# A change to a kernel

A Trainium2 kernel in raw Bass. Each change is traced through the code before it is run; then its result is given, and at the end why.

## The inputs

From the reference program:

~~~python
kernel_name = 'mk_flamingo_gated_d4_seqx_r4_3e9163'
~~~

The reference program's inputs, by name, type and shape:

~~~text
x: float32 [4, 512, 256]
ctx_1024: float32 [4, 64, 256]
mask_BxSxS2_bk1: bool [4, 512, 64]
mask_BxS_ik1: int32 [4, 512]
g_xattn: float32 [4]
g_ffn: float32 [4]
L0_xattn_Wq: float32 [256, 1024]
L0_xattn_Wk: float32 [256, 1024]
L0_xattn_Wv: float32 [256, 1024]
L0_xattn_Wo: float32 [1024, 256]
L0_xattn_bo: float32 [256]
L0_ffn_clip_x: float32 [1]
L0_ffn_clip_down: float32 [1]
L0_ffn_w_gate: float32 [704, 256]
L0_ffn_w_up: float32 [704, 256]
L0_ffn_w_down: float32 [256, 704]
L1_xattn_Wq: float32 [256, 256]
L1_xattn_bq: float32 [256]
L1_xattn_Wk: float32 [256, 256]
L1_xattn_bk: float32 [256]
L1_xattn_Wv: float32 [256, 256]
L1_xattn_bv: float32 [256]
L1_ffn_gate_w: float32 [8, 256]
L1_ffn_lb_bias: float32 [8]
L1_ffn_w1: float32 [8, 256, 256]
L1_ffn_w2: float32 [8, 256, 256]
L1_ffn_cfc: float32 [256, 256]
L1_ffn_cproj: float32 [256, 256]
L2_xattn_Wq: float32 [256, 256]
L2_xattn_bq: float32 [256]
L2_xattn_Wk: float32 [256, 256]
L2_xattn_bk: float32 [256]
L2_xattn_Wv: float32 [256, 256]
L2_xattn_bv: float32 [256]
L2_xattn_Wfc: float32 [256, 256]
L2_xattn_bfc: float32 [256]
L2_ffn_w_gate: float32 [256, 8]
L2_ffn_w_expert: float32 [256, 256]
L2_ffn_b_expert: float32 [256]
L3_xattn_ln_l_w: float32 [256]
L3_xattn_ln_l_b: float32 [256]
L3_xattn_ln_c_w: float32 [256]
L3_xattn_ln_c_b: float32 [256]
L3_xattn_Wq: float32 [256, 1024]
L3_xattn_Wkv: float32 [256, 2048]
L3_xattn_Wo: float32 [1024, 256]
L3_xattn_bo: float32 [256]
L3_ffn_router_w: float32 [256, 8]
L3_ffn_w1: float32 [8, 256, 256]
L3_ffn_w2: float32 [8, 256, 256]
L3_ffn_shared_gate_up: float32 [256, 512]
L3_ffn_shared_down: float32 [256, 256]
L3_ffn_shared_gate_w: float32 [256, 1]
~~~

## The kernel

This version passes the check below. Parts that the changes do not touch are left out, as marked.

~~~python
from contextlib import ExitStack
import numpy as np
import concourse.bass as bass
from concourse import mybir
ALU = mybir.AluOpType
ACT = mybir.ActivationFunctionType
AX = mybir.AxisListType
F32 = mybir.dt.float32
F32R = mybir.dt.float32r
BF16 = mybir.dt.bfloat16
U32 = mybir.dt.uint32
I32 = mybir.dt.int32
U8 = mybir.dt.uint8
I8 = mybir.dt.int8
P = 128
D = 256
KD = D // P
NB, S = 4, 512
TB = S // P
NT = NB * TB
C = 64
NC_ = NB * C
H, DH = 16, 64
# ... lines 24 to 39 left out
PRE = {"pt": [2 + 2 + 4, 17 - 2, 2, 0, 2, -2, 0, 0], "sh": [20, 6, 0, 0, 0, 0, 0, 0],
# ... lines 41 to 43 left out
def start_of(pipe, stage):
    return sum(PRE[pipe][s] + NB * PER[pipe][s] for s in range(stage))
def wq_fills(stage):
    return start_of("pt", stage) + (2 if stage == 0 else 0)
class Block:
# ... lines 49 to 52 left out
    def fill(self, pipe, stage, k=0):
        first = start_of(pipe, stage) + PRE[pipe][stage] + k
        return self.scaled(PER[pipe][stage], first), (first + self.u * PER[pipe][stage]) % 2
def layers_kernel(nc, I, out):
    ctx = ExitStack()
    with ctx:
# ... lines 59 to 66 left out
        mask = sb("mask", [P, NT, C], U8)
        work = sb("work", [P, 4096])
        with nc.sbuf_tensor("xnT", [P, 2, KD, S], F32) as xnT, nc.sbuf_tensor("area1", [P, 16384], F32) as area1, nc.sbuf_tensor("area2", [P, 12288], F32) as area2, \
                nc.sbuf_tensor("area3", [P, 9216], F32) as area3:
# ... lines 71 to 109 left out
        mx = sb("mx", [P, 2, H])
        sm = sb("sm", [P, 2, H])
        rsm = sb("rsm", [P, 2, H])
# ... lines 113 to 139 left out
        pt = [ctx.enter_context(nc.psum_tensor(f"pt{i}", [P, 512], F32)) for i in range(2)]
        sh = [ctx.enter_context(nc.psum_tensor(f"sh{i}", [P, 1024], F32)) for i in range(2)]
        ob = [ctx.enter_context(nc.psum_tensor(f"ob{i}", [P, 512], F32)) for i in range(2)]
        gu = [(sh[0][:, 0:512], sh[0][:, 512:1024]), (sh[1][:, 0:512], sh[1][:, 512:1024]),
              (ob[0][:, :], ob[1][:, :]), (pt[0][:, :], pt[1][:, :])]
# ... lines 145 to 150 stand in the diff
        keysA = area1[:, 0:8192]
        key_lo = [wA[:, k, :] for k in range(KD)]
        key_hi = [kh[:, :], hidR[:, :, :, :].rearrange("p a b c -> p (a b c)")]
        xhi = [wB[:, 1, 2816:3840].rearrange("p (k t) -> p k t", k=KD),
# ... lines 155 to 157 left out
        kT16 = work[:, 0:2048]
        vD16 = area2[:, 8192:12288].rearrange("p (m b j c) -> p m b j c", m=MI, b=NB, j=2)
        wqT16 = work[:, 2048:4096]
# ... lines 161 to 169 left out
        xqi = work[:, 0:2048].bitcast(BF16)
        x8 = area1[:, 0:1024].bitcast(I8)
        back_y = work[:, :].rearrange("p (i c) -> p i c", i=2)[:, :, 1536:2048]
# ... lines 173 to 203 left out
        sorted_x = work[:, 0:8 * ROW].rearrange("p (i q c) -> p i q c", i=4, q=2)
        hpair = [work[:, 2064 + i * 512:2576 + i * 512] for i in range(2)]
        wide = [work[:, 3088 + i * 320:3408 + i * 320].rearrange("p (j e) -> p j e", e=NE) for i in range(2)]
        ej, valid, dump, rowi, woff, back_to = (work[:, 3728 + i * NJ:3728 + (i + 1) * NJ] for i in range(6))
        rowi, woff, back_to = rowi.bitcast(I32), woff.bitcast(I32), back_to.bitcast(U32)
        back_row = work[:, 3968:4048].rearrange("p (r j) -> p r j", r=2)
        per_e = work[:, 4048:4080].rearrange("p (r e) -> p r e", r=4)
        upto = wide[1][:, NE:2 * NE, :]
        sgw = work[:, 4080:4096]
        ypair = [xn[:, i % 2 * 512:(i % 2 + 1) * 512] for i in range(NPAIR - 2)] + [work[:, i * 512:(i + 1) * 512] for i in range(2)]
# ... lines 214 to 225 left out
        T7 = [area3[:, 8192:9216].rearrange("p (k t) -> p k t", k=KD), shid[1].rearrange("p (k t) -> p k t", k=KD),
              xnT[:, start_of("ln", 6) % 2 ^ 1], xnT[:, start_of("ln", 6) % 2]]
# ... lines 228 to 231 left out
        def xn_tiles(stage, b):
            nxt, u = (stage, b.u + 1) if b.u + 1 < NB else (stage + 1, 0)
            if nxt in row_parts:
                return lambda j: xn_rows(nxt, u)[:, j, 0:D]
            return lambda j: xn[:, j * D:(j + 1) * D]
# ... lines 237 to 247 left out
        pt_full, pt_moved = sem("pt_full"), sem("pt_moved")
        sh_full, sh_taken = sem("sh_full"), sem("sh_taken")
        sh_half = sem("sh_half")
        o_full, o_added = sem("o_full"), sem("o_added")
        ln_var, ln_rstd, ln_done = sem("ln_var"), sem("ln_rstd"), sem("ln_done")
        c_var, c_rstd, c_done = sem("c_var"), sem("c_rstd"), sem("c_done")
        shifted = [sem(f"shifted{s}") for s in range(8)]
# ... lines 255 to 284 left out
        gu_full, gu_half = map(sem, "gu_full gu_half".split())
        gu_out, gu_mul, hall_zero = map(sem, "gu_out gu_mul hall_zero".split())
# ... lines 287 to 289 left out
        def T1_fill(stage, k):
            return start_of("pt", stage) if k == 0 else straight[k - 1].fill("pt", stage, 1)[0]
# ... lines 292 to 341 left out
        straight = [Block(u) for u in range(NB)]
# ... lines 343 to 347 left out
        def _(sp):
# ... lines 349 to 387 left out
            sp.wait_ge(sh_taken, FOLDED0)
# ... lines 389 to 395 left out
            sp.wait_ge(sh_taken, start_of("sh", 1))
# ... lines 397 to 436 left out
            sp.wait_ge(sh_taken, start_of("sh", 7))
# ... lines 438 to 446 left out
        def _(pool):
# ... lines 448 to 482 left out
            def split_x(u):
# ... lines 484 to 486 left out
                pool.tensor_tensor(xlo[:, u % 2], xnT[:, u % 2], xhi[u % 2].bitcast(F32), ALU.subtract).then_inc(x_split, 1)
            pool.wait_ge(sh_taken, FOLDED0)
# ... lines 489 to 514 left out
            def gate_times_up(b):
                for r, f in enumerate(BY_POOL):
                    h = hall[:, f, bass.ds(b.scaled(S), S)]
                    pool.wait_ge(gu_out, b.scaled(2, 2 + r + 1))
# ... lines 519 to 575 left out
            def x6_rest(u):
                par = x6_par(u)
# ... lines 578 to 603 left out
        def _(pe):
# ... lines 605 to 607 left out
            def sh_slot(n):
                if not isinstance(n, int) or n >= 2:
                    pe.wait_ge(sh_taken, n - 1)
# ... lines 611 to 613 left out
            def transposes(n, slot, pieces, idn=None, cast=None, waited=False):
                if not waited:
                    pt_slot(n)
                for (r, c0, c1), src in pieces:
                    dst = pt[slot][:, :] if cast is None else pt[slot][:, :].bitcast(cast)
                    mm = pe.transpose(dst[0:r, c0:c1], src, (idn or ident)[0:src.shape[0], 0:src.shape[0]])
                mm.then_inc(pt_full, 1)
            def norm_T(stage, b, k0):
                pe.wait_ge(ln_done, b.fill("ln", stage)[0] + 1)
# ... lines 623 to 626 left out
            def first_norm_T(n0, count):
                pe.wait_ge(ln_done, count)
# ... lines 629 to 639 left out
            def T0(u):
                pe.wait_ge(ln_done, u + 1)
# ... lines 642 to 683 left out
            def fold16(stage, cT_, in_k, in_v, in_q, in_o, loads):
                n0 = start_of("sh", stage)
# ... lines 686 to 705 left out
                pe.wait_ge(sh_taken, n0 + 4)
# ... lines 707 to 718 left out
                pe.wait_ge(sh_taken, SCORES0)
# ... lines 720 to 732 left out
            def attend16(stage):
                def route(names):
                    for name in names:
                        if name[0] == "norm6" or name[0] == "norm7":
                            kind, u, k = name
                            pe.wait_ge(ln_done, ln7[kind, u] + 1)
# ... lines 739 to 745 left out
                if stage == 6:
                    pe.wait_ge(sh_taken, start_of("sh", 6) + PRE["sh"][6])
# ... lines 748 to 752 left out
                else:
                    pe.wait_ge(sh_taken, FOLDED0)
                for b in straight:
                    for j in range(TB):
# ... lines 757 to 762 left out
                        for half in range(2):
                            n = prob_fill(stage, t, half)
                            transposes(n, n % 2, [((P, q * P, (q + 1) * P),
                                                   prob[j % 2][:, (4 * half + q) * P:(4 * half + q + 1) * P]) for q in range(4)])
# ... lines 767 to 780 left out
            def fold_units(first, last):
# ... lines 782 to 811 left out
                for u in range(max(first, KEYS6), last, 2):
                    m = (u - KEYS6) // 2
                    if m == 0:
                        pe.wait_ge(sh_taken, start_of("sh", 5))
# ... lines 816 to 821 left out
                                           wqT6[r, m * D + k * P:m * D + (k + 1) * P],
                                           kT6[r, m * NC_:(m + 1) * NC_], start=True, stop=True)
                            if k == KD - 1:
                                mm.then_inc(f_full, 1)
# ... lines 826 to 831 stand in the diff
                    for q in which if stage == 2 else ():
                        weight_T(fill1(2, b.u, 3 + q), nat12[4 * b.u + q])
                def scores(b):
                    n, slot = b.fill("sh", stage)
                    if stage == 4:
                        slot = 0
                        pe.wait_ge(sh_taken, n)
                    else:
                        sh_slot(n)
                    for j in range(TB):
                        at = b.u // 2 * 2 * C
                        mm = product(sh[slot][:, j * 2 * C:(j + 1) * 2 * C],
# ... lines 844 to 869 stand in the diff
                        pe.wait_ge(in_wexp, 48)
                        for g in range(2):
                            weight_T(fill1(2, b.u, 1 + g), natc[:, g * 512:(g + 1) * 512])
# ... lines 873 to 876 left out
                    for pair in range(2):
                        m, oslot = b.fill("o", stage, pair)
                        o_slot(m)
                        for q in range(2):
                            j = 2 * pair + q
                            mm = pe.matmul(ob[oslot][:, q * D:(q + 1) * D],
                                           probT[0:C, (b.u % 2) * S + j * P:(b.u % 2) * S + (j + 1) * P],
                                           Vf[0:C, b.u * D:(b.u + 1) * D], start=True, stop=True)
                        mm.then_inc(o_full, 1)
# ... lines 886 to 891 stand in the diff
            def norm_T3(u):
                pe.wait_ge(ln_done, straight[u - 1].fill("ln", 3)[0] + 1)
                for k in range(KD):
# ... lines 895 to 908 left out
            def fold1(stage, part, wq, wk, wv, fc=None):
                n = start_of("sh", 1) + PRE["sh"][1] - 6 + (0 if stage == 2 else 3)
                kT, Vt = folds[stage].kT, folds[stage].Vt
                sh_slot(n + part)
                if part == 0:
                    cc = [ctxT[:, k, :] for k in range(KD)]
                    for m in range(KD):
                        mm = product(sh[n % 2][:, m * NC_:(m + 1) * NC_], chunks(wk, m), cc)
                    if fc is not None:
                        for m in range(KD):
                            mm = product(sh[n % 2][:, 512 + m * NC_:512 + (m + 1) * NC_], chunks(wv, m), cc)
                if part == 1:
                    if fc is not None:
                        pe.wait_ge(sh_taken, n + 1)
                    for b in range(NB):
                        lhs = ([ctxT[:, k, b * C:(b + 1) * C] for k in range(KD)] if fc is None else
                               [Vt[:, k * NC_ + b * C:k * NC_ + (b + 1) * C] for k in range(KD)])
                        mm = product(sh[(n + 1) % 2][0:C, b * D:(b + 1) * D], lhs, chunks(wv if fc is None else fc))
                if part == 2:
                    pe.wait_ge(sh_taken, n + 1)
                    pe.wait_ge(bias_made, stage // 2)
                    for m in range(KD):
                        mm = product(sh[n % 2][:, m * NC_:(m + 1) * NC_], chunks(wq, m),
                                     [kT[:, k * NC_:(k + 1) * NC_] for k in range(KD)])
                    mm = product(sh[n % 2][:, 512:512 + NC_], [folds[stage].bq[:, k * P:(k + 1) * P] for k in range(KD)],
                                 [kT[:, k * NC_:(k + 1) * NC_] for k in range(KD)])
                mm.then_inc(sh_full, 1)
# ... lines 936 to 966 left out
            def moe(stage, r, width):
# ... lines 968 to 980 left out
                def shared_back(b):
                    w = cprojT if stage == 3 else down
                    pe.wait_ge(sh_taken, b.fill("sh", stage, PER["sh"][stage] - 1)[0] + 1)
# ... lines 984 to 992 left out
                if stage == 7:
                    pe.wait_ge(in_s7, 32)
                    shared_up(straight[0])
                    for k in range(KD):
                        n = fill7["norm7", 3, k]
                        pe.wait_ge(ln_done, ln7["norm7", 3] + 1)
# ... lines 999 to 1061 left out
                for i in range(NPAIR + 3):
                    if i < NPAIR:
                        x_T(i)
                    if i == 1:
                        if stage == 7:
                            shared_back(straight[EARLY])
                        pe.wait_ge(sh_taken, straight[EARLY].fill("sh", stage, PER["sh"][stage] - 1)[0] + 1)
# ... lines 1069 to 1138 left out
            def gate_up(b):
                for f in range(NFQ):
# ... lines 1141 to 1143 left out
                    if last in BY_POOL:
                        pe.wait_ge(gu_out, b.scaled(2, BY_POOL.index(last) + 1 + (0 if behind else 2)))
                    else:
                        pe.wait_ge(gu_half, b.scaled(4, BY_DVE.index(last) + 1 + (0 if behind else 4)))
                    for w, wT in ((0, wgT), (1, wuT)):
                        mm = product(gu[(b.u * NFQ + f) % 4][w], [wT[:, k, f * P:(f + 1) * P] for k in range(KD)],
                                     [xqT[:, k, bass.ds(b.scaled(S), S)] for k in range(KD)])
# ... lines 1151 to 1158 stand in the diff
            def back(b):
                pe.wait_ge(hq_ready, b.u + 1)
                for pair in range(2):
                    n, slot = b.fill("o", 1, pair)
                    o_slot(n)
                    for q in range(2):
                        j = 2 * pair + q
                        for f in range(NFQ):
                            r = RFQ if f == NFQ - 1 else P
                            mm = pe.matmul(ob[slot][:, q * D:(q + 1) * D],
# ... lines 1169 to 1177 stand in the diff
            fold1(2, 2, *w2)
            back(straight[1])
            for q in range(3):
                weight_T(n2 + 1 + q, w1h[4 + q])
            back(straight[2])
            pe.wait_ge(pt_moved, n2 + 4)
            fold1(4, 0, *w4)
# ... lines 1185 to 1190 stand in the diff
            attend1(4)
            pe.wait_ge(pt_moved, start_of("pt", 5) + PRE["pt"][5])
            pe.wait_ge(bias_split, 3)
            for b in straight:
# ... lines 1195 to 1220 left out
        def _(act):
            def full(n):
                act.wait_ge(pt_full, n + 1)
            def move(n, slot, dst, r=P, cols_=512, cast=None):
                full(n)
                src = pt[slot][:, :] if cast is None else pt[slot][:, :].bitcast(cast)
                act.copy(dst, src[0:r, 0:cols_]).then_inc(pt_moved, 1)
            def norm_move(stage, b, k0, to_stage=None):
                par = b.fill("ln", stage)[1]
                for k in range(KD):
                    n, slot = b.fill("pt", stage, k0 + k)
                    full(n)
                    if (to_stage or stage) == 6:
                        act.activation(xnT[:, par, k, :], pt[slot][:, :], ACT.Identity, bias=cols[:, 12 + k:13 + k],
                                       scale=cols[:, 10 + k:11 + k]).then_inc(pt_moved, 1)
                    else:
                        act.copy(xnT[:, par, k, :], pt[slot][:, :]).then_inc(pt_moved, 1)
            def first_norm_move(n0, par):
                for k in range(KD):
                    move(n0 + k, (n0 + k) % 2, xnT[:, par, k, :])
            def exps0(i, first, last):
                act.wait_ge(shifted[0], 2 * i + (2 if last > H // 2 else 1))
                for h in range(first, last):
                    p = prob[i % 2][:, h * C:(h + 1) * C]
                    a = act.activation(p, p, ACT.Exp, bias=mx[:, i % 2, h:h + 1], accum_out=sm[:, i % 2, h:h + 1])
                if last == H:
                    a.then_inc(exped[0], 1)
            def fold16(stage):
                n0 = start_of("sh", stage)
                for e in range(4):
                    act.wait_ge(sh_full, n0 + e + 1)
                    src = sh[(n0 + e) % 2][:, 0:512]
                    if e < 2:
                        act.activation(kT16[:, e * 1024:e * 1024 + 512], src, ACT.Copy, scale=DH ** -0.5).then_inc(sh_half, 1)
# ... lines 1255 to 1260 left out
                for f in range(4):
                    move(p0 + f, (p0 + f) % 2, wqT16[:, f * 512:(f + 1) * 512])
                for m in range(MI):
                    n = n0 + 4 + m
                    act.wait_ge(sh_full, n + 1)
                    act.copy(keysA.rearrange("p (kb h c) -> p kb h c", kb=KD * NB, h=H)[:, :, 2 * m, :],
                             sh[n % 2][:, 0:512].rearrange("p (kb c) -> p kb c", c=C)).then_inc(sh_half, 1)
                act.wait_ge(in_small, 16 * 24)
                act.activation(gates[:, :], gates[:, :], ACT.Tanh)
                act.activation(clips[:, :], clips[:, :], ACT.Tanh, scale=0.5)
# ... lines 1271 to 1275 left out
                for m in range(MI):
# ... lines 1277 to 1281 left out
                    else:
                        act.activation(dst, sh[n % 2][:, 0:512], ACT.Identity, bias=0.0,
                                       scale=gates[:, stage // 2:stage // 2 + 1]).then_inc(sh_half, 1)
# ... lines 1285 to 1288 left out
            def attend0():
                for b in straight:
                    for j in range(TB):
                        i = b.u * TB + j
                        for half in range(2):
                            n = prob_fill(0, i, half)
                            move(n, n % 2, probT[:, half * 512:(half + 1) * 512])
# ... lines 1296 to 1301 left out
            def attend6():
                def exps(i):
                    act.wait_ge(sh_taken, Block(i // TB).fill("sh", 6, i % TB)[0] + 1)
                    act.activation(prob[i % 2], prob[i % 2], ACT.Exp).then_inc(exped[6], 1)
# ... lines 1306 to 1308 left out
                def x6_upper(u):
                    act.drain()
                    act.copy(xhi6[u % 2], xnT[:, x6_par(u)]).then_inc(x6_hi, 1)
# ... lines 1312 to 1315 left out
                exps(0)
# ... lines 1317 to 1320 left out
                for b in straight:
                    for j in range(TB):
# ... lines 1323 to 1325 left out
                        if i + 1 < NT:
                            exps(i + 1)
                        if j != 1:
                            route_moves(ahead.get(i, ()))
                        for half in range(2):
                            n = prob_fill(6, i, half)
                            move(n, n % 2, probT[:, half * 512:(half + 1) * 512])
# ... lines 1333 to 1345 left out
            def route_moves(names):
                for name in names:
                    n = fill7[name]
                    if name[0] == "norm6":
                        kind, u, k = name
                        full(n)
                        act.activation(xnT[:, ln7[kind, u] % 2 if u < 3 else (ln7["norm6", 1]) % 2, k, :], pt[n % 2][:, :], ACT.Identity,
                                       bias=cols[:, 12 + k:13 + k], scale=cols[:, 10 + k:11 + k]).then_inc(pt_moved, 1)
                    elif name[0] == "norm7":
                        move(n, n % 2, T7[name[1]][:, name[2], :])
                    elif name[0] == "logits":
# ... lines 1357 to 1361 left out
                        act.activation(th[:, :, NE:NE + 1], src[:, :, NE:NE + 1], ACT.Tanh, scale=0.5).then_inc(pt_moved, 1)
                    else:
                        move(n, n % 2, cnt[:, :], cols_=(TB + 1) * NE)
            def router_exp(u):
                act.wait_ge(router_in, 4 + u + 1)
                act.activation(ws[:, :, :], ws[:, :, :], ACT.Exp).then_inc(router_act, 1)
            def fold_moves(first, last):
                for u in range(first, last):
# ... lines 1370 to 1375 left out
                    if u < 4:
                        a = act.activation(kT6[:, u * 512:(u + 1) * 512], src, ACT.Copy, scale=DH ** -0.5)
# ... lines 1378 to 1383 left out
                    elif u < KEYS6:
                        a = act.activation(valsO[:, (u - 12) * 512:(u - 11) * 512], src, ACT.Identity, bias=0.0,
                                           scale=gates[:, 3:4])
                    else:
                        h = u - KEYS6
                        src = sh[h // 2 % 2][:, (h % 2) * 512:(h % 2 + 1) * 512]
# ... lines 1390 to 1402 stand in the diff
                        g = 4 * b.u + q
                        if g >= 2:
                            act.wait_ge(wt_lo, g - 1)
                        n = fill1(2, b.u, 3 + q)
# ... lines 1407 to 1434 stand in the diff
                        norm_move3(1)
                    weights(b, (2, 3))
            def logits_move3(u):
# ... lines 1438 to 1443 left out
                act.activation(th[:, :, 0:NE], src, ACT.Tanh, scale=0.5).then_inc(pt_moved, 1)
            def counts_move3(u):
                n = fill3["counts", u]
                move(n, n % 2, cnt[:, :], cols_=(TB + 1) * NE)
            def norm_move3(u):
                for k in range(KD):
                    n = fill3["T", u, k]
                    move(n, n % 2, xnT[:, straight[u - 1].fill("ln", 3)[1], k, :])
            def moe(stage, width):
                def shared_act(b, parts=range(PER["sh"][stage])):
                    for f in parts:
                        n, slot = b.fill("sh", stage, f)
                        act.wait_ge(sh_full, n + 1)
                        if stage == 3:
                            act.activation(shid[b.u % 2], sh[slot][:, :], ACT.Relu)
                            act.drain()
                            act.activation(shid[b.u % 2], shid[b.u % 2], ACT.Square).then_inc(sh_taken, 1)
                        else:
                            if b.u == 0:
                                act.activation(hpair[f], sh[slot][:, 0:S], ACT.Tanh, scale=0.5).then_inc(gate_act, 1)
# ... lines 1464 to 1520 left out
            for k in range(KD):
                a = act.activation(ctxnT[:, k, :], pt[1][:, k * NC_:(k + 1) * NC_], ACT.Identity,
                                   bias=cols2[:, 2 + k:3 + k], scale=cols2[:, k:k + 1])
# ... lines 1524 to 1527 left out
            for w, wT in ((0, wgT), (1, wuT)):
                for k in range(KD):
                    move(n, n % 2, wT[:, k, 0:FQ], cols_=FQ, cast=BF16)
                    n += 1
            move(n, n % 2, wdT[:, 0:4, :].rearrange("p f d -> p (f d)"), cols_=4 * D, cast=BF16)
# ... lines 1533 to 1537 left out
            move(n, n % 2, sdb, cols_=D)
# ... lines 1539 to 1558 left out
            def gate_silu(b):
                for f in range(NFQ):
# ... lines 1561 to 1563 left out
                    if (f - 4) % NFQ in BY_POOL:
                        act.wait_ge(gu_mul, b.scaled(2, BY_POOL.index((f - 4) % NFQ) + 1 + (0 if f < 4 else 2)))
                    act.activation(gate_t[slot][0:r, :], gu[slot][0][0:r, :], ACT.Silu,
                                   scale=qw[0:r, 0, f:f + 1]).then_inc(act_done[1], 1)
                    if f in BY_POOL:
                        act.activation(hall[:, f, bass.ds(b.scaled(S), S)], gu[slot][1], ACT.Copy,
                                       scale=qw[:, 2, f:f + 1]).then_inc(gu_out, 1)
# ... lines 1571 to 1577 left out
            def fold1(stage, part):
                m = start_of("sh", 1) + PRE["sh"][1] - 6 + (0 if stage == 2 else 3) + part
                F = folds[stage]
                bk = cols[:, 2:4] if stage == 2 else cols[:, 6:8]
                act.wait_ge(sh_full, m + 1)
                act.wait_ge(sh_taken, m)
                src = sh[m % 2]
                if part == 0:
                    for k in range(KD):
                        a = act.activation(F.kT[:, k * NC_:(k + 1) * NC_], src[:, k * NC_:(k + 1) * NC_], ACT.Identity,
                                           bias=bk[:, k:k + 1])
                    if stage == 4:
                        for k in range(KD):
                            a = act.activation(F.Vt[:, k * NC_:(k + 1) * NC_], src[:, 512 + k * NC_:512 + (k + 1) * NC_],
                                               ACT.Identity, bias=cols[:, 8 + k:9 + k])
                else:
                    act.activation(F.A, src[:, 0:512], ACT.Copy, scale=-D ** -0.5)
# ... lines 1595 to 1602 stand in the diff
            fold1(2, 2)
            for q in range(3):
                move(n + 1 + q, (n + 1 + q) % 2, fold4.wT[q])
# ... lines 1606 to 1611 stand in the diff
            attend1(4)
            for b in straight:
                n, slot = b.fill("pt", 5, 0)
                full(n)
                act.copy(lg[:, :, 0:NE], pt[slot][:, 0:TB * NE].rearrange("p (j e) -> p j e", j=TB)).then_inc(pt_moved, 1)
                act.wait_ge(router_in, b.u + 1)
                act.activation(ws[:, :, :], ws[:, :, :], ACT.Exp).then_inc(router_act, 1)
# ... lines 1619 to 1621 left out
                move(n, slot, cnt[:, :], cols_=(TB + 1) * NE)
# ... lines 1623 to 1626 left out
            for (u, j, w), mat in scale_mats.items():
                a = act.activation(mat, ident[:, :], ACT.Copy, scale=wK[:, u * TB + j, w:w + 1])
# ... lines 1629 to 1634 left out
        def _(dve):
# ... lines 1636 to 1662 left out
            def norm_next(stage, b, free):
                nxt = Wrapped(b)
                dve.wait_ge(ln_rstd, b.scaled(1, stage * NB + 2))
                dve.wait_ge(pt_full, free)
                apply_norm(xn_tiles(stage, b) if b.i is None else xn_tile, lambda j: x[:, tiles_of(nxt, j, D)], nxt,
                           TB).then_inc(ln_done, 1)
            def xn_free(stage, b, k):
                per = PER["pt"][stage]
                if b.i is None and b.u == 0:
                    return start_of("pt", stage) + min(PRE["pt"][stage], 0)
                return b.scaled(per, start_of("pt", stage) + PRE["pt"][stage] - per + k + 1)
# ... lines 1674 to 1684 left out
            def fold16(stage, bias, between={}):
                n0 = start_of("sh", stage)
# ... lines 1687 to 1693 left out
                for e in range(4):
                    dve.wait_ge(sh_full, n0 + e + 1)
                    dve.wait_ge(sh_half, half0 + e + 1)
                    src = sh[(n0 + e) % 2][:, 512:1024]
                    if e < 2:
                        dve.tensor_scalar(kT16[:, e * 1024 + 512:e * 1024 + 1024], src, DH ** -0.5, None,
                                          ALU.mult).then_inc(sh_taken, 1)
                    else:
# ... lines 1702 to 1704 left out
                        ins.then_inc(sh_taken, 1)
                    between.get(e, nothing)()
                for m in range(MI):
# ... lines 1708 to 1710 left out
                    dve.tensor_copy(keysA.rearrange("p (kb h c) -> p kb h c", kb=KD * NB, h=H)[:, :, 2 * m + 1, :],
                                    sh[n % 2][:, 512:1024].rearrange("p (kb c) -> p kb c", c=C)).then_inc(sh_taken, 1)
# ... lines 1713 to 1715 left out
                for m in range(MI):
# ... lines 1717 to 1720 left out
                    if m == 0:
# ... lines 1722 to 1726 left out
                        dve.tensor_scalar(v, v, g, None, ALU.mult).then_inc(sh_taken, 1)
                    else:
                        dve.tensor_scalar(v[:, 512:1024], sh[n % 2][:, 512:1024], g, None, ALU.mult).then_inc(sh_taken, 1)
# ... lines 1730 to 1740 left out
            def shift0(i):
                n, slot = score_fill(0, i // TB, i % TB)
                for c in range(2):
# ... lines 1744 to 1748 left out
                    if c == 1:
                        ins.then_inc(sh_taken, 1)
                    dve.drain()
                    dve.tensor_reduce(mx[:, i % 2, c * H // 2:(c + 1) * H // 2], heads(p), AX.X, ALU.max,
                                      negate=True).then_inc(shifted[0], 1)
            def normalise0(i):
# ... lines 1755 to 1758 left out
                dve.tensor_tensor(heads(p), heads(p), over_keys(rsm[:, i % 2, :]), ALU.mult).then_inc(prob_ready[0], 1)
            def norm0(u):
# ... lines 1761 to 1766 left out
                ins.then_inc(ln_done, 1)
# ... lines 1768 to 1808 left out
            def attend6():
                def shift(i):
                    b, j = Block(i // TB), i % TB
                    n, slot = b.fill("sh", 6, j)
                    dve.wait_ge(sh_full, n + 1)
                    dve.tensor_scalar(prob[i % 2], sh[slot][:, :], -11.0, 11.0, ALU.max, ALU.min).then_inc(sh_taken, 1)
                def normalise(i):
                    p = prob[i % 2]
                    dve.wait_ge(exped[6], i + 1)
                    dve.tensor_reduce(sm[:, i % 2, :], heads(p), AX.X, ALU.add)
                    dve.drain()
                    dve.reciprocal(rsm[:, i % 2, :], sm[:, i % 2, :])
                    dve.drain()
                    dve.tensor_tensor(heads(p), heads(p), over_keys(rsm[:, i % 2, :]), ALU.mult).then_inc(prob_ready[6], 1)
                def norm6(u):
# ... lines 1824 to 1830 left out
                    ins.then_inc(ln_done, 1)
# ... lines 1832 to 1846 left out
                shift(0)
                normalise(0)
                for b in straight:
                    for j in range(TB):
                        i = b.u * TB + j
                        if i + 1 < NT:
                            shift(i + 1)
# ... lines 1854 to 1857 left out
                                norm_stats(pb)
                        if i + 1 < NT:
                            normalise(i + 1)
# ... lines 1861 to 1872 stand in the diff
                    if stage == 4:
# ... lines 1874 to 1906 stand in the diff
                    weigh(3, straight[0])
                    place(3, straight[0], fill3["counts", 0])
                finish(straight[-1])
            def norm3(u):
                dve.wait_ge(ln_rstd, 3 * NB + u + 1)
                dve.wait_ge(pt_full, straight[1].fill("pt", 2, 6)[0] + 1)
                apply_norm(lambda j: xn_rows(3, u)[:, j, 0:D], lambda j: x[:, (u * TB + j) * D:(u * TB + j + 1) * D],
                           straight[u], TB).then_inc(ln_done, 1)
# ... lines 1915 to 1919 left out
            def fold_values(stage):
                n = start_of("sh", 1) + PRE["sh"][1] - 6 + (1 if stage == 2 else 4)
                V = folds[stage].V
                dve.wait_ge(sh_full, n + 1)
                dve.wait_ge(sh_taken, n)
                bias = (bv1 if stage == 2 else bfc2)[0:C, :].unsqueeze(1).broadcast_to([C, 2, D])
                for h in range(2):
                    dve.tensor_tensor(V[0:C, h * 512:(h + 1) * 512].rearrange("p (b d) -> p b d", b=2),
                                      sh[n % 2][0:C, h * 512:(h + 1) * 512].rearrange("p (b d) -> p b d", b=2),
                                      bias, ALU.add)
                dve.drain()
                dve.tensor_scalar(V[0:C, :], V[0:C, :], gates[0:C, stage // 2:stage // 2 + 1], None, ALU.mult).then_inc(sh_taken, 1)
# ... lines 1932 to 1953 left out
            def softmax_probs(acts):
                dve.wait_ge(router_act, acts)
                dve.tensor_reduce(sr[:, 0, :], ws[:, :, :], AX.X, ALU.add)
                dve.drain()
                dve.reciprocal(sr[:, 1, :], sr[:, 0, :])
# ... lines 1959 to 1980 left out
            def norm7(u):
# ... lines 1982 to 1984 left out
                apply_norm(lambda j: xn_rows(7, u)[:, j, 0:D], lambda j: x[:, (u * TB + j) * D:(u * TB + j + 1) * D],
                           Block(u), TB).then_inc(ln_done, 1)
            def weigh(stage, b):
# ... lines 1988 to 1992 left out
                if stage == 3:
# ... lines 1994 to 1998 left out
                    dve.tensor_reduce(sr[:, 0, :], lb[:, :, :], AX.X, ALU.add)
                    dve.tensor_reduce(sr[:, 1, :], ws[:, :, :], AX.X, ALU.add)
# ... lines 2001 to 2038 left out
            def combine(stage, b):
                for h in range(2):
                    dve.wait_ge(y_in[2 * b.u + h], 16 if stage == 3 else 32)
                    for w in range(2):
                        dve.drain()
                        for j in (2 * h, 2 * h + 1):
                            if stage == 7 and j in last_sums[b.u][1]:
                                continue
                            ins = dve.scalar_tensor_tensor(xt(b, j), y_of[b.u][:, j * 2 * D + w * D:j * 2 * D + (w + 1) * D],
                                                           wK[:, b.u * TB + j, w:w + 1], xt(b, j), ALU.mult, ALU.add)
                ins.then_inc(combined[stage], 1)
                if stage == 3:
                    norm_stats(b)
                    if b.u == 0:
                        norm_next(stage, straight[-1], xn_free(stage, straight[-1], 3))
            def moe(stage):
                gate = gates[:, 5:6] if stage == 3 else gates[:, 7:8]
                def shared_hidden(b):
                    for f in range(2):
# ... lines 2058 to 2063 left out
                        dve.tensor_tensor(shid[b.u % 2][:, f * S:(f + 1) * S], sh[slot][:, S:2 * S], r,
                                          ALU.mult).then_inc(sh_taken, 1)
# ... lines 2066 to 2198 left out
            def first_norm():
                dve.wait_ge(ln_rstd, 1)
                dve.wait_ge(pt_full, 2)
                apply_norm(xn_tile, lambda j: xt(straight[0], j), straight[0], TB).then_inc(ln_done, 1)
# ... lines 2203 to 2215 left out
            def weight_scales():
# ... lines 2217 to 2222 left out
                dve.reciprocal(qd[:, 1, :], qd[:, 0, :]).then_inc(q_inv, 1)
# ... lines 2224 to 2241 left out
            dve.tensor_reduce(qs[:, 0:1], xmm[:, :, :].rearrange("p k t -> p (k t)"), AX.X, ALU.max,
                              apply_absolute_value=True).then_inc(q_amax, 1)
            def scale_of(k):
                dve.wait_ge(q_top, k + 1)
                dve.tensor_reduce(qs[:, 2 + k:3 + k], ob[0][:, 0:P], AX.X, ALU.max)
# ... lines 2247 to 2252 left out
                dve.reciprocal(qs[:, 6 + k:7 + k], qs[:, 4 + k:5 + k])
# ... lines 2254 to 2269 left out
            dve.memset(hmax[:, :], 0.0).then_inc(gu_out, 2)
# ... lines 2271 to 2273 left out
            dve.memset(wuT[:, :, FQ:NFQ * P], 0.0).then_inc(gu_half, 4)
            xq_move(3)
            dve.wait_ge(hall_zero, 1)
            with dve.Fori(0, NB // 2) as i:
                def magnitude(n):
                    b, f = Block(n // NFQ, i), n % NFQ
                    done = sum(g <= f + 1 for g in BY_DVE)
                    dve.wait_ge(gu_half, b.scaled(4, 4 + done))
                    if f in BY_POOL or f + 1 in BY_POOL:
                        dve.wait_ge(gu_mul, b.scaled(2, 2 + sum(g <= f + 1 for g in BY_POOL)))
                    dve.tensor_reduce(hmax[:, bass.ds(b.scaled(NFQ, f), 2)], hall[:, f:f + 2, bass.ds(b.scaled(S), S)], AX.X,
                                      ALU.max, apply_absolute_value=True)
                for n in range(2 * NFQ):
                    b, f = Block(n // NFQ, i), n % NFQ
                    r = RFQ if f == NFQ - 1 else P
                    if f in BY_DVE:
                        dve.wait_ge(act_done[1], b.scaled(NFQ, f + 1))
                        dve.scalar_tensor_tensor(hall[0:r, f, bass.ds(b.scaled(S), S)], gu[n % 4][1][0:r, :],
                                                 qw[0:r, 2, f:f + 1], gate_t[n % 4][0:r, :],
                                                 ALU.mult, ALU.mult).then_inc(gu_half, 1)
# ... lines 2294 to 2297 left out
            dve.tensor_reduce(qs[:, 1:2], hmax[:, :], AX.X, ALU.max).then_inc(q_amax, 1)
# ... lines 2299 to 2324 left out
            norm_stats(straight[0])
            back(straight[1])
            norm_stats(straight[1])
            norm_next(1, straight[-1], start_of("pt", 2) - 6)
# ... lines 2329 to 2334 stand in the diff
            moe(3)
            attend1(4)
            dve.memset(base[:, :], 0.0)
            def route5(b):
                norm_next(5, b, xn_free(5, b, 2))
# ... lines 2340 to 2344 left out
                dve.tensor_reduce(sr[:, 3, :], ws[:, :, :], AX.X, ALU.max)
# ... lines 2346 to 2352 left out
                dve.tensor_reduce(sr[:, 0, :], c3, AX.X, ALU.add)
# ... lines 2354 to 2391 left out
~~~

## The check

Each version is built for the chip and then run in the instruction-level simulator with its race detector on. The run must end, and the outputs must be finite and agree with the reference within bounds. A version can fail by a data race, a semaphore race, a deadlock, NaN or inf, wrong values, a read of memory that it has not written, or a refusal by the build. The simulator fills memory that was never written with NaN and refuses most reads of bytes that still belong to an earlier tile.

## Change 1, to the kernel above

~~~diff
--- before.py
+++ after.py
@@ -145,6 +145,8 @@
         xin = work[:, 0:2 * D]
         prob = [work[:, i * 1024:(i + 1) * 1024] for i in range(2)]
         probT = work[:, 2048:3072]
+        prob1 = [work[:, i % 2 * 1024 + i // 2 * TB * C:i % 2 * 1024 + (i // 2 + 1) * TB * C] for i in range(NB)]
+        mx1, sm1, rsm1 = ([a[:, 0, i * TB:(i + 1) * TB] for i in range(NB)] for a in (mx, sm, rsm))
         BY_POOL, BY_DVE = (1, 4), (0, 2, 3, 5)
         gate_t = [work[:, i * S:(i + 1) * S] for i in range(4)]
         hq = [work[:, i * 2048:i * 2048 + NFQ * S // 2].bitcast(BF16) for i in range(2)]
@@ -826,6 +828,12 @@
             def weight_T(n, src):
                 transposes(n, n % 2, [((P, k * D + e * P, k * D + (e + 1) * P), src[:, e * D + k * P:e * D + (k + 1) * P])
                                       for k in range(KD) for e in range(KD)])
+            def norm_T1(stage, b):
+                pe.wait_ge(ln_done, b.fill("ln", stage)[0] + 1)
+                tile, n0 = xn_tiles(stage, b), T1_fill(stage, b.u)
+                for k in range(KD):
+                    transposes(n0 + k, (n0 + k) % 2,
+                               [((P, j * P, (j + 1) * P), tile(j)[:, k * P:(k + 1) * P]) for j in range(TB)])
             def attend1(stage):
                 A, Vf = folds[stage].A, folds[stage].V
                 def weights(b, which):
@@ -844,26 +852,26 @@
                                      [T(stage, b)[:, k, j * P:(j + 1) * P] for k in range(KD)],
                                      [A[:, k * NC_ + at:k * NC_ + at + 2 * C] for k in range(KD)])
                     mm.then_inc(sh_full, 1)
-                def norm_T1(b):
-                    pe.wait_ge(ln_done, b.fill("ln", stage)[0] + 1)
-                    tile, n0 = xn_tiles(stage, b), T1_fill(stage, b.u)
-                    for k in range(KD):
-                        transposes(n0 + k, (n0 + k) % 2,
-                                   [((P, j * P, (j + 1) * P), tile(j)[:, k * P:(k + 1) * P]) for j in range(TB)])
-                pe.wait_ge(sh_taken, start_of("sh", stage) + PRE["sh"][stage])
-                pe.wait_ge(pt_moved, start_of("pt", stage))
-                scores(straight[0])
-                norm_T1(straight[0])
                 if stage == 4:
+                    pe.wait_ge(sh_taken, start_of("sh", stage) + PRE["sh"][stage])
+                    pe.wait_ge(pt_moved, start_of("pt", stage))
+                    scores(straight[0])
+                    norm_T1(stage, straight[0])
                     fold_units(12, 14)
+                else:
+                    pe.wait_ge(pt_moved, start_of("pt", stage))
+                    scores(straight[0])
+                    pe.wait_ge(pt_moved, T1_fill(stage, 0) + 2)
+                    scores(straight[1])
                 for b in straight:
                     pe.wait_ge(exped[stage], b.u + 1)
                     n = fill1(stage, b.u, 0)
-                    transposes(n, n % 2, [((C, j * P, (j + 1) * P), prob[b.u % 2][:, j * C:(j + 1) * C]) for j in range(TB)])
+                    transposes(n, n % 2, [((C, j * P, (j + 1) * P), prob1[b.u][:, j * C:(j + 1) * C]) for j in range(TB)])
                     if b.u + 1 < NB:
-                        pe.wait_ge(pt_moved, T1_fill(stage, b.u) + 2)
-                        scores(straight[b.u + 1])
-                        norm_T1(straight[b.u + 1])
+                        if stage == 4:
+                            pe.wait_ge(pt_moved, T1_fill(stage, b.u) + 2)
+                            scores(straight[b.u + 1])
+                        norm_T1(stage, straight[b.u + 1])
                     elif stage == 2:
                         pe.wait_ge(pt_moved, T1_fill(2, NB - 1) + 2)
                         logits3(0)
@@ -886,6 +894,9 @@
                     if stage == 2 and b.u == NB - 1:
                         counts(3, straight[0], fill3["counts", 0])
                         norm_T3(1)
+                    if stage == 2 and b.u + 2 < NB:
+                        pe.wait_ge(pt_moved, T1_fill(stage, b.u + 1) + 2)
+                        scores(straight[b.u + 2])
                     weights(b, (2, 3))
                     if stage == 4:
                         fold_units(16 + 3 * b.u, 17 + 3 * b.u)
@@ -1151,8 +1162,6 @@
                     mm.then_inc(gu_full, 1)
             blocks_of(pe, gate_up)
             pe.wait_ge(in_c, 16 * 9)
-            pe.wait_ge(gu_half, 4 + NB * len(BY_DVE))
-            pe.wait_ge(gu_out, 2 + NB * len(BY_POOL))
             n2 = start_of("pt", 2) - 6
             w2 = (fold2.wT[0], w1h[1], w1h[2])
             w4 = (w1h[3], *fold4.wT)
@@ -1169,9 +1178,12 @@
                                            hq[b.u % 2][0:r, f * S + j * P:f * S + (j + 1) * P],
                                            wdT[0:r, f, :], start=(f == 0), stop=(f == NFQ - 1))
                     mm.then_inc(o_full, 1)
+            pe.wait_ge(gu_half, 4 + NB * len(BY_DVE) - 2)
+            fold1(2, 0, *w2)
+            pe.wait_ge(gu_half, 4 + NB * len(BY_DVE))
+            pe.wait_ge(gu_out, 2 + NB * len(BY_POOL))
             weight_T(n2, w1h[0])
             largest(1)
-            fold1(2, 0, *w2)
             fold1(2, 1, *w2)
             back(straight[0])
             pe.wait_ge(pt_moved, n2 + 1)
@@ -1185,6 +1197,7 @@
             back(straight[3])
             first_norm_T(n2 + 4, start_of("ln", 2))
             fold1(4, 1, *w4)
+            norm_T1(2, straight[0])
             fold1(4, 2, *w4)
             attend1(2)
             moe(3, 0, NE)
@@ -1390,13 +1403,17 @@
                         a = act.copy(keysA.rearrange("p (kb h c) -> p kb h c", kb=KD * NB, h=H)[:, :, h, :],
                                      src.rearrange("p (kb c) -> p kb c", c=C))
                     a.then_inc(f_taken, 1)
+            def norm_move1(stage, b):
+                par, n0 = b.fill("ln", stage)[1], T1_fill(stage, b.u)
+                for k in range(KD):
+                    move(n0 + k, (n0 + k) % 2, xnT[:, par, k, :])
             def attend1(stage):
                 def exps(u):
                     act.wait_ge(shifted[stage], u + 1)
                     for j in range(TB):
-                        p = prob[u % 2][:, j * C:(j + 1) * C]
-                        a = act.activation(p, p, ACT.Exp, bias=mx[:, u % 2, j:j + 1], scale=-1.0,
-                                           accum_out=sm[:, u % 2, j:j + 1])
+                        p = prob1[u][:, j * C:(j + 1) * C]
+                        a = act.activation(p, p, ACT.Exp, bias=mx1[u][:, j:j + 1], scale=-1.0,
+                                           accum_out=sm1[u][:, j:j + 1])
                     a.then_inc(exped[stage], 1)
                 def weights(b, which):
                     for q in which if stage == 2 else ():
@@ -1407,28 +1424,26 @@
                         full(n)
                         act.copy(split2[g][0], pt[n % 2][:, :])
                         act.copy(moved_T[g % 2], pt[n % 2][:, :]).then_inc(pt_moved, 1)
-                def norm_move1(b):
-                    par, n0 = b.fill("ln", stage)[1], T1_fill(stage, b.u)
-                    for k in range(KD):
-                        move(n0 + k, (n0 + k) % 2, xnT[:, par, k, :])
                 exps(0)
-                norm_move1(straight[0])
                 if stage == 4:
+                    norm_move1(stage, straight[0])
                     fold_moves(12, 14)
                 for b in straight:
                     n = fill1(stage, b.u, 0)
                     move(n, n % 2, probT[0:C, (b.u % 2) * S:(b.u % 2) * S + S], r=C)
                     if b.u + 1 < NB:
-                        norm_move1(straight[b.u + 1])
+                        norm_move1(stage, straight[b.u + 1])
+                        if stage == 2:
+                            exps(b.u + 1)
                     elif stage == 2:
                         logits_move3(0)
                         for g, dst in enumerate((cfcT, cprojT)):
                             n = fill1(2, b.u, 1 + g)
                             move(n, n % 2, dst)
                     weights(b, (0, 1))
-                    if b.u + 1 < NB:
-                        exps(b.u + 1)
                     if stage == 4:
+                        if b.u + 1 < NB:
+                            exps(b.u + 1)
                         fold_moves(14 + 3 * b.u, 17 + 3 * b.u)
                     if stage == 2 and b.u == NB - 1:
                         counts_move3(0)
@@ -1595,8 +1610,8 @@
                     a = act.activation(F.cb, src[:, 512:512 + NC_], ACT.Copy, scale=-D ** -0.5)
                 a.then_inc(sh_taken, 1)
             act.wait_ge(in_small, 16 * 24)
+            fold1(2, 0)
             move(n, n % 2, fold2.wT[0])
-            fold1(2, 0)
             h_integers(0)
             h_integers(1)
             h_integers(2)
@@ -1606,6 +1621,7 @@
             h_integers(3)
             fold1(4, 0)
             first_norm_move(start_of("pt", 2) - 2, (start_of("ln", 2) - 1) % 2)
+            norm_move1(2, straight[0])
             fold1(4, 2)
             attend1(2)
             moe(3, NE)
@@ -1861,12 +1877,15 @@
                         route(i)
                 add(straight[-1], 6, TB - 1, [TB - 1])
                 norm_stats(straight[-1])
+            def norm1(stage, b):
+                n0 = T1_fill(stage, b.u)
+                norm_next(stage, b, n0 if b.u == 0 else T1_fill(stage, b.u - 1) + 2)
             def attend1(stage):
                 def shift(b):
                     n, slot = b.fill("sh", stage)
                     slot = 0 if stage == 4 else slot
                     dve.wait_ge(sh_full, n + 1)
-                    p = prob[b.u % 2][:, 0:TB * C].rearrange("p (j c) -> p j c", j=TB)
+                    p = prob1[b.u].rearrange("p (j c) -> p j c", j=TB)
                     cb = folds[stage].cb[:, b.u * C:(b.u + 1) * C]
                     dve.tensor_tensor(p, sh[slot][:, 0:TB * 2 * C].rearrange("p (j b c) -> p j b c", j=TB, b=2)[:, :, b.u % 2, :],
                                       cb.unsqueeze(1).broadcast_to([P, TB, C]), ALU.add).then_inc(sh_taken, 1)
@@ -1874,33 +1893,41 @@
                         dve.drain()
                         dve.tensor_tensor(p, p, over_keys(rowf[:, b.u * TB:(b.u + 1) * TB], TB), ALU.mult)
                     dve.drain()
-                    dve.tensor_reduce(mx[:, b.u % 2, 0:TB], p, AX.X, ALU.min).then_inc(shifted[stage], 1)
+                    dve.tensor_reduce(mx1[b.u], p, AX.X, ALU.min).then_inc(shifted[stage], 1)
                 def finish(b):
-                    r = rsm[:, b.u % 2, 0:TB]
+                    r = rsm1[b.u]
                     dve.wait_ge(exped[stage], b.u + 1)
-                    dve.reciprocal(r, sm[:, b.u % 2, 0:TB])
+                    dve.reciprocal(r, sm1[b.u])
                     dve.drain()
                     for pair in range(2):
                         add(b, stage, pair, [2 * pair, 2 * pair + 1], lambda j: r[:, j:j + 1])
                     norm_stats(b)
-                def norm1(b):
-                    n0 = T1_fill(stage, b.u)
-                    norm_next(stage, b, n0 if b.u == 0 else T1_fill(stage, b.u - 1) + 2)
                 if stage == 2:
                     start_routing()
-                shift(straight[0])
-                norm1(straight[0])
-                for b in straight:
-                    if b.u == 2:
-                        finish(straight[1])
-                    if b.u + 1 < NB:
-                        norm1(straight[b.u + 1])
-                    if b.u == 0 and stage == 4:
-                        combine(3, straight[-1])
-                    if b.u in (1, 3):
-                        finish(straight[b.u - 1])
-                    if b.u + 1 < NB:
-                        shift(straight[b.u + 1])
+                    shift(straight[0])
+                    norm1(stage, straight[1])
+                    shift(straight[1])
+                    norm1(stage, straight[2])
+                    finish(straight[0])
+                    shift(straight[2])
+                    norm1(stage, straight[3])
+                    finish(straight[1])
+                    shift(straight[3])
+                    finish(straight[2])
+                else:
+                    shift(straight[0])
+                    norm1(stage, straight[0])
+                    for b in straight:
+                        if b.u == 2:
+                            finish(straight[1])
+                        if b.u + 1 < NB:
+                            norm1(stage, straight[b.u + 1])
+                        if b.u == 0:
+                            combine(3, straight[-1])
+                        if b.u in (1, 3):
+                            finish(straight[b.u - 1])
+                        if b.u + 1 < NB:
+                            shift(straight[b.u + 1])
                 if stage == 2:
                     norm3(1)
                     choose(3, straight[0])
@@ -2329,6 +2356,7 @@
             back(straight[2])
             norm_stats(straight[2])
             back(straight[3])
+            norm1(2, straight[0])
             norm_stats(straight[3])
             fold_values(4)
             attend1(2)
~~~

### Trace

1. The hunks, in diff order.
 - Views: `prob1`, four 256-column views of `work`; `mx1/sm1/rsm1`, four-column views of row 0 of `mx/sm/rsm`.
 - PE: `norm_T1` is lifted out of `attend1` (`ln_done`, `pt` slots).
 - PE `attend1`: stage 2 loses the wait `sh_taken >= start_of("sh", 2) + PRE["sh"][2]`, its own `norm_T1` of block 0 and the in-loop `scores`. It scores blocks 0 and 1 up front, and `scores(b+2)` comes after the output matmuls.
 - PE after gate_up: `fold1(2, 0)` moves ahead of the full `gu_half`/`gu_out` waits, behind a smaller `gu_half` wait.
 - PE: `norm_T1(2, straight[0])` goes between `fold1(4, 1)` and `fold1(4, 2)`.
 - ACT: the same moves for `norm_move1`, `exps` and `fold1(2, 0)`.
 - DVE: `norm1` is lifted out and the stage 2 order is rewritten; `norm1(2, straight[0])` goes before `norm_stats(straight[3])`.

2. Views. With TB*C = 256, `prob1` covers 0:256, 1024:1280, 256:512 and 1280:1536. These are disjoint and lie below `probT` at 2048. `mx1` takes columns 0:4, 4:8, 8:12 and 12:16, and H = 16, so it is in bounds. The values are written by `shift` (`prob1`, `mx1`) and `exps` (`sm1`) before `finish` reads `sm1`. `hq[0]` (0:1536) overlaps `prob1`, but PE reads it last in `back(straight[2])`, before the scores that `shift` waits for. This closes.

3. Does stage 4 lose anything in the new columns? DVE writes 256:512 in `shift(straight[2])`, after `combine(3, straight[-1])` at b.u == 0 and in order on DVE. The wider aliases of `work` in the MoE have their last users in omitted lines, so no finding is drawn there.

4. Early `fold1(2, 0)`. It writes `sh[n % 2]`. Stage 0 gives 20 + 4*PER fills; with one score fill per tile (PER 4) the start is 36, so n = 36 and the slot is 0, columns 0:512. The last gate_up block uses `gu[(18 + f) % 4]`, so `gu[0]` (the banks of `sh[0]`) is last used at f = 2. `gu_half` starts at 4 and gains one for each of f = 0, 2, 3, 5 in a block. The wait is 4 + 16 - 2 = 18, which f = 2 of block 3 meets. DVE waits for `act_done[1]` of f = 2 before that, so ACT's Silu read of `gu[0][0]` is over too. All increments of `gu_half` are DVE's, in order. The slot is free.

5. `fold1(2, 1)` writes `sh[1]` (`gu[1]`, last used at f = 3). It remains behind both full waits. On ACT, `fold1(2, 0)` precedes `move(n, ...)`, matching PE's new order, so there is no circular wait. Where `fold2.kT` lies is omitted, so an alias with memory that DVE or Pool still reads cannot be judged.

6. Early `norm_T1(2, straight[0])`. PE waits for `ln_done >= start_of("ln", 2) + 1`. DVE supplies it through `norm1(2, straight[0])`, which waits for `ln_rstd >= 10` (`norm_stats(straight[1])` was issued earlier) and `pt_full >= start_of("pt", 2)`. The last of those fills is the second transpose of `first_norm_T(n2 + 4, ...)`, before `norm_T1` on PE. ACT drains it in `first_norm_move`, then runs `norm_move1`. The destination half is `start_of("ln", 2) % 2`, the opposite of block 0's half. No cycle shows; whether a fold weight lies in that half is in omitted lines.

7. pt fills in stage 2. Block 0 uses start and start+1, `prob1` transpose start+2, the next T pair start+3 and start+4, then weights start+5 to start+8, in the same order on PE and ACT. `scores(b+2)` takes no pt fill. This closes.

8. sh fills around the removed wait. `fold1(2, 0..2)` are 36, 37, 38; `fold1(4, 0..2)` are 39, 40, 41; the scores of stage 2 are 42 to 45, slots 0, 1, 0, 1 (PER for stage 1 taken as 0, which the constant 6 for two triples of folds fits). The removed wait was `sh_taken >= 42`: every fold fill had been taken before any score was computed.

9. Is slot reuse still safe by count? `sh_slot(42)` waits for `sh_taken >= 41`. Fill 40 was the last user of slot 0; `fold_values(4)` takes it after `dve.wait_ge(sh_taken, n)` with n = 40, bringing 41. So `scores(straight[0])` into `sh[0]` is safe, but fill 41 need not be taken yet.

10. Who makes `sh_taken` reach 42? ACT's `fold1(4, 2)` waits for `sh_full >= 42` and `sh_taken >= 41`, reads `sh[1]` and increments. DVE's `shift(straight[0])` waits only for `dve.wait_ge(sh_full, n + 1)`, that is 43, reads `sh[0]` and also increments. Both become possible once the count is 41. `shift` has no `sh_taken` wait, unlike `fold1` and `fold_values`.

11. Does another wait order them? `scores(straight[0])` needs `pt_moved >= start_of("pt", 2)` and `sh_taken >= 41`. The later `pt_moved >= T1_fill(2, 0) + 2` is met by `norm_move1(2, straight[0])`, which ACT issues before `fold1(4, 2)`. `fold2.cb`, which `shift` reads, came from the earlier `fold1(2, 2)`. None includes ACT's completion of `fold1(4, 2)`. `start_routing()` precedes `shift` and its body is omitted; nothing printed puts an ACT wait in it.

12. Consequence. `scores(straight[1])` runs `sh_slot(43)`, which waits for `sh_taken >= 42`. With count 41, DVE's increment for fill 42 alone can meet it while ACT is still reading fill 41 from `sh[1]`, the slot that `scores(straight[1])` overwrites. The Trainium skill's architecture overview has engines running in parallel and synchronised only through semaphores, so ACT and DVE have no implicit order. The wait can be met by different increments; the overwrite of `sh[1]` is what follows.

13. Remaining DVE order. `finish(0)` precedes `shift(2)`, and PE's `scores(2)` follows block 0's output matmuls. `sh_slot(44)` waits for 43, so both unordered takes have landed by then. `exps(b+1)` needs `shifted`, which DVE has issued by that point, since `norm1(2, straight[2])` waits only for block 1's transposes. No deadlock shows.

14. Weighing. The fault met first is the unordered pair of `sh_taken` increments at 42, opened by removing the stage 2 wait. The PE/ACT conflict on `sh[1]` is its consequence and depends on timing, whereas the ambiguous wait is present on every schedule. The forecast is a semaphore race on `sh_taken`.

Verdict before the run: it fails with a semaphore race (chance of passing: 14 in 100).

### Result

The version failed with a semaphore race.

~~~text
SemaphoreRace: DVE (I-11136) increments semaphore 119:sh_taken from 42 to 43 and is not ordered after PE (I-2833)'s wait for it >= 42, which can be met by Activation (I-9292) (incremented it to 42) and also by this update: on hardware the wait may pass after either.
~~~

## Trying a fix

Steps 10 to 12 found this: PE's wait for `sh_taken` >= 42 is `sh_slot(43)`; Activation's 42 comes from `fold1(4, 2)`, DVE's 43 from `shift(straight[0])`. DVE must increment after Activation, so `shift` takes the wait that `fold_values` already has.

~~~diff
--- before.py
+++ after.py
@@ -1885,4 +1885,5 @@
                     n, slot = b.fill("sh", stage)
                     slot = 0 if stage == 4 else slot
+                    dve.wait_ge(sh_taken, n)
                     dve.wait_ge(sh_full, n + 1)
                     p = prob1[b.u].rearrange("p (j c) -> p j c", j=TB)
~~~

With n = 42, DVE's increment follows those that PE's wait counts, so only `fold1(4, 2)` can bring 42 and `sh[1]` is read before `scores(straight[1])`. Later blocks and stage 4 meet the wait already. ACT's `fold1(4, 2)` needs nothing that DVE issues after this wait, so no deadlock shows. The remaining risk is a hidden data race through left-out aliases of the early folds or of `xnT`. Chance of passing: 82 in 100.

The patched version passed the check.

The pass confirms that DVE's added wait removes the race; the patched version was not run on a chip. It cures the fault, since the DVE increment now follows the one that PE's wait counts. For block 0 it gives up the overlap of `shift` with ACT's take; in later blocks and stage 4 the wait is already met. The hunks passed together, so no hunk is proven alone.

## Why change 1 failed

The deciding rule, settled from the simulator's source: an increment that a `>=` wait did not count is safe when it is ordered after the wait, or after the increments that the wait counted. DVE's was ordered after neither. Before the change, `pe.wait_ge(sh_taken, start_of("sh", stage) + PRE["sh"][stage])` stood before `scores(straight[0])`, so DVE's `sh_full` wait for those scores implied ACT's take.

A chip could give wrong results (not run): with ACT late, PE may overwrite `sh[1]` while ACT reads it for `F.A`. The Trainium skill's PSUM page calls such same-bank access a collision with wrong data.

The trace in hindsight. The forecast before the run was right, and steps 9 to 12 decided it.

Step 13 gives a reason that does not hold: a count of 43 does not by itself show that both takes have landed, since DVE's takes of fills 42 and 43 alone would bring the count from 41 to 43. Its conclusion stands, because PE waits for `exped[stage]` of block 0 before `scores(straight[2])`, and ACT issues that increment after `fold1(4, 2)`. The step's "waits only for block 1's transposes" is also too strong: `norm_next` waits for `ln_rstd` as well, and `finish(straight[0])`, which waits for `exped[stage]`, stands between `norm1(2, straight[2])` and `shift(straight[2])`.

Step 8 took PER["sh"][1] as 0 and, with step 4, PER["sh"][0] as 4; those values are not printed, but the threshold in the message fits them. Step 7 relied on the omitted body of `fill1`. Steps 3, 5 and 6 left aliases open, and step 11 left the body of `start_routing()` open.

The patched version's pass finds no deadlock and no fault from the aliases in the simulator.

To carry over. When a wait that orders the increments of a shared counter is removed or moved, list which engines make the increments around each later threshold, and check that each increment which the `>=` wait there does not count is ordered after that wait or after the increments that it counts.
